# A change to a kernel

A Trainium2 kernel in raw Bass. Each change is traced through the code before it is run; then its result is given, and at the end why.

## The inputs

From the reference program:

~~~python
kernel_name = 'mk_seq_postln_d1_jaxref_r2_9bd3cb'
~~~

The reference program's inputs, by name, type and shape:

~~~text
L0_attn_x: float32 [4, 2048, 512]
L0_attn_band_importance: float32 [1, 1024]
L0_attn_Wq: float32 [512, 512]
L0_attn_bq: float32 [512]
L0_attn_Wk: float32 [512, 512]
L0_attn_bk: float32 [512]
L0_attn_Wv: float32 [512, 512]
L0_attn_bv: float32 [512]
L0_attn_Wo: float32 [512, 512]
L0_attn_bo: float32 [512]
L0_attn_gamma: float32 [512]
L0_attn_beta: float32 [512]
L0_ffn_weight: float32 [512, 512]
~~~

## The kernel

This version passes the check below. Parts that the changes do not touch are left out, as marked.

~~~python
from contextlib import ExitStack
import numpy as np
import concourse.bass as bass
from concourse import mybir
ALU = mybir.AluOpType
ACT = mybir.ActivationFunctionType
AX = mybir.AxisListType
F32 = mybir.dt.float32
F32R = mybir.dt.float32r
BF16 = mybir.dt.bfloat16
P = 128
NB, L, D = 4, 2048, 512
NH, HD = 16, 32
LBAND = 1024
TOPK = 3
HG = 4
NG = NH // HG
NS = NB * NG
IC = D // P
QB = 512
NQB = L // QB
NKC = L // P
UNITS = HG * (QB // P) * NQB
SCALE = 1.0 / float(np.sqrt(HD))
LN_EPS = 1e-5
MASKED = -2.0 ** 80
MAGIC = 1.5 * 2.0 ** 23
RMASK, RM0, RSTACK, RALL = 96, 97, 97, 99
PAD, FOUND = -5.0, -7.0
NPB = 6
NSTK = 3 * 16
NBLK = NG * NQB
NSB, NMB = 3, 3
PE_SUMS = [5, 10, 14, 15]
POOL_SUMS = [c for c in range(NKC) if c not in PE_SUMS]
NADD = len(POOL_SUMS) - 1
ADD_OF = {c: max(i - 1, 0) for i, c in enumerate(POOL_SUMS)}
UNIT_CHUNKS = range(1, 14)
NT = L // P
LN1, LN2, LN3 = range(3)
AGE = {LN1: 1, LN2: 2, LN3: 5}
STEPS = NT + AGE[LN3]
NST = 3
KEY_STEP = NT - 1
def unit_places():
    places = {c: [[], [], [], []] for c in range(NKC)}
    for u in range(UNITS):
        c, k = divmod(u * 5 * len(UNIT_CHUNKS) // UNITS, 5)
        places[UNIT_CHUNKS[c]][min(k, 3)].append(u)
    return places
def former_chunk(c):
    if c >= NPB:
        return c - NPB, False
    return max(k for k in range(NKC) if k % NPB == c), True
def block_of(eng, b, i):
    return eng.Fori(b * NBLK + i, b * NBLK + i + 1)
def wait_alone(eng, sem, value, passed):
    eng.wait_ge(sem, value)
    eng.sem_inc(passed, 1)
def step_of(eng, b):
    return eng.Fori(b, b + 1)
def norms_of(s):
    return [k for k in (LN1, LN2, LN3) if 0 <= s - AGE[k] < NT]
def moments_by(s):
    return sum(len(norms_of(r)) for r in range(s + 1))
def stored_by(k, t):
    return len([i for i in range(t) if i % NST == k])
def batch_done(eng, c_st, b, passed):
    for k in range(NST):
        wait_alone(eng, c_st[k], b * (16 * stored_by(k, NT)) + 16 * stored_by(k, NT), passed)
def build(nc, x, xT, wT, bqkv, woT, w_ffn, band, gamma, beta, bo, had, out):
    units_at = unit_places()
    ctxT = nc.dram_tensor("ctxT_dram", (NS, P, L), F32, kind="Internal").ap()
    with ExitStack() as ctx:
        def sb(name, shape, dt=F32):
            return ctx.enter_context(nc.sbuf_tensor(name, shape, dt))
        def sem(name):
            return ctx.enter_context(nc.semaphore(name))
        kst = [sb(f"kst{i}", [P, HG, L], F32R) for i in range(2)]
        qst = [sb(f"qst{i}", [P, HG, QB], F32R) for i in range(2)]
        vst = sb("vst", [P, 2, NKC, P])
# ... lines 82 to 88 left out
        wq = sb("wq", [P, IC, P])
        bias = sb("bias", [P, 3 * NG])
# ... lines 91 to 96 left out
        ident = sb("ident", [P, P])
        identb = sb("identb", [P, P], BF16)
        ones = sb("ones", [P, P])
        hadm = sb("hadm", [P, P])
        ternT = sb("ternT", [P, IC, D], BF16)
        wscale = sb("wscale", [P, D])
        small = sb("small", [P, 64])
        band_buf = vst[0:1].rearrange("p a c d -> p (a c d)")[:, 0:2 * (LBAND + 8)].rearrange("p (a n) -> p a n", a=2)
        stats = sb("stats", [P, 3, 6])
        mv = sb("mv", [P, 3, 2])
        lnv = sb("lnv", [P, 2, 3, 5])
        qsc = sb("qsc", [P, 2, 4])
        eps = sb("eps", [P, 1])
        magic = sb("magic", [P, 1])
        rows = prob[:].rearrange("p a b c -> p (a b) c")
# ... lines 112 to 125 left out
        ps_s = ctx.enter_context(nc.psum_tensor("ps_s", [P, NSB, QB], F32))
        ps_o = ctx.enter_context(nc.psum_tensor("ps_o", [P, QB], F32))
        ps_z = ctx.enter_context(nc.psum_tensor("ps_z", [P, QB], F32))
        ps_m = ctx.enter_context(nc.psum_tensor("ps_m", [P, NMB, QB], F32))
        ps_wo = [ps_s[:, t, :] for t in range(3)]
        ps_ht, ps_qt, ps_h = ps_o[:, :], ps_z[:, :], ps_m[:, 0, :]
        ps_f = [ps_m[:, 1 + t, :] for t in range(2)]
        ps_tern = [ps_s[:, 0, :], ps_s[:, 1, :], ps_s[:, 2, :], ps_m[:, 2, :]]
        wf = rows[:, 0:4, :]
        ternb = rows[:, 4:6, :].rearrange("p a n -> p (a n)").bitcast(BF16).rearrange("p (c n) -> p c n", c=IC)
        neg, diag = rows[:, 6, :], rows[:, 7, :]
        band_row = rows[0:1, 8:10, :].rearrange("p a n -> p (a n)")
        band_all = band_buf[0:1, 0, :]
        band_e, band_e_pad = band_all[:, 0:LBAND], band_all[:, LBAND:]
        band_all2 = band_buf[0:1, 1, :]
        band_s = small[0:1, 16:32]
        qmask = qst[0][0:1].rearrange("p h x -> p (h x)")
        passed = sem("passed")
        band_ld = sem("band_ld")
        wf_ld = sem("wf_ld")
        had_ld = sem("had_ld")
        bias_ld = sem("bias_ld")
        mask_ld = sem("mask_ld")
        wkv_ld = sem("wkv_ld")
        wq_ld = sem("wq_ld")
        xq_ld = sem("xq_ld")
        q_stk = sem("q_stk")
# ... lines 153 to 156 left out
        idf = sem("idf")
# ... lines 158 to 160 left out
        dstep = sem("dstep")
        tern_ok = sem("tern_ok")
        tern_t = sem("tern_t")
        tern_c = sem("tern_c")
        kproj = sem("kproj")
        vproj = sem("vproj")
# ... lines 167 to 169 left out
        v_cp = sem("v_cp")
        q_hi = sem("q_hi")
        q_lo = sem("q_lo")
# ... lines 173 to 177 left out
        mcp = sem("mcp")
# ... lines 179 to 183 left out
        zrec = sem("zrec")
# ... lines 185 to 213 left out
        k_stk = [sem("k_stk0"), sem("k_stk1")]
# ... lines 215 to 220 left out
        def _(sp):
            def batch_of(b, blk):
                return b if blk < NBLK else (b + 1) & (NB - 1)
            def load_x(dst, batch, blk):
                return sp.dma_start(dst, xT.rearrange("(c p) t -> p c t", p=P)[:, :, bass.ds(batch * L + blk * QB, QB)])
            def load_w(dst, which, g):
                return sp.dma_start(dst, wT[which].rearrange("(c p) n -> p c n", p=P)[:, :, g * P:(g + 1) * P])
            def stack(dst, parts, done):
                for r, part in enumerate(parts):
                    sp.dma_start(dst[HD * r:HD * r + HD].bitcast(F32), part.bitcast(F32)).then_inc(done, 16)
            def keys_quarter(stage, b, s, t):
                wait_alone(sp, vproj, stage * NQB + t + 1, passed)
                if t < 2:
                    load_x(xk[:, t], batch_of(b, s * NQB), t + 2).then_inc(xk_ld[t], 16)
                else:
                    load_x(xk[:, t - 2], batch_of(b, (s + 1) * NQB), t - 2).then_inc(xk_ld[t - 2], 16)
                wait_alone(sp, k_hi, stage * NQB + t + 1, passed)
                sp.wait_ge(k_lo, stage * NQB + t + 1)
                stack(kst[s % 2][:, :, t * QB:(t + 1) * QB], (hi[:, t % 2], lo[:, t % 2], hi[:, t % 2]), k_stk[t % 2])
            def keys(stage, b, s):
                for t in range(NQB):
                    keys_quarter(stage, b, s, t)
                next_weights(s)
            def next_weights(s):
                load_w(wkv[:, 0], 1, (s + 1) % NG).then_inc(wkv_ld, 16)
                load_w(wkv[:, 1], 2, (s + 1) % NG).then_inc(wkv_ld, 16)
            def queries(f, b, k):
                sp.wait_ge(q_hi, f + 1)
                sp.wait_ge(q_lo, f + 1)
                stack(qst[k % 2], (hi[:, 0], hi[:, 0], lo[:, 0]), q_stk)
                load_x(xq[:], batch_of(b, k + 1), (k + 1) % NQB).then_inc(xq_ld, 16)
                load_w(wq[:], 0, (k + 1) // NQB % NG).then_inc(wq_ld, 16)
            def maxima(f, k):
                sp.wait_ge(mcp, f + 1)
                for r in range(2):
                    row = qst[k % 2][RM0 + r:RM0 + r + 1].rearrange("p h x -> p (h x)")
                    sp.dma_start(row.bitcast(F32), mrow[HG * NQB * r:HG * NQB * (r + 1), :].bitcast(F32)).then_inc(q_cur, 16)
            def store_context(n, i, stage):
                wait_alone(sp, cbias, n + 2, passed)
                j = i % NQB
                sp.dma_start(ctxT[bass.ds(stage, 1), :, j * QB:(j + 1) * QB].rearrange("s p l -> p (s l)"), obuf[:])\
                    .then_inc(cst, 16)
            def tokens(b, last):
                wait_alone(sp, pv, (b + 1) * (NBLK * NKC) + NKC, passed)
                sp.wait_ge(zdone, (b + 1) * NBLK + 1)
                sp.wait_ge(cst, (b + 1) * (NBLK * 16) + 16)
                sp.dma_start(wo_sb, woT.rearrange("(g p) n -> p g n", p=P)).then_inc(c_par, 16)
                sp.dma_start(gam, gamma.partition_broadcast(P)).then_inc(c_par, 16)
                sp.dma_start(bet, beta.partition_broadcast(P)).then_inc(c_par, 16)
                sp.dma_start(bob, bo.partition_broadcast(P)).then_inc(c_par, 16)
                for t in range(2):
                    sp.wait_ge(k_stk[t], (b * NG + NG + (0 if last else 1)) * (2 * NSTK))
                wait_alone(sp, q_stk, (b * NBLK + NBLK + (0 if last else 2)) * NSTK, passed)
                def load_context(b, t):
                    sp.dma_start(tC[t % 2].rearrange("p (g n) -> p g n", g=NG),
                                 ctxT.rearrange("s p l -> p s l")[:, bass.ds(b * NG, NG), t * P:(t + 1) * P])\
                        .then_inc(c_ldc[t % 2], 16)
                def load_rows(b, t):
                    sp.dma_start(tX[t % 2], x[bass.ds(b * L + t * P, P), :]).then_inc(c_ldx[t % 2], 16)
                def store(b, t):
                    wait_alone(sp, c_o, b * NT + (t + 1), passed)
                    sp.dma_start(out[bass.ds(b * L + t * P, P), :], tO[t % NST]).then_inc(c_st[t % NST], 16)
                for t in range(2):
                    with step_of(sp, b) as bb:
                        load_rows(bb, t)
                        load_context(bb, t)
                for s in range(-1, STEPS):
                    with step_of(sp, b) as bb:
                        if 0 <= s + 1 < NT - 2:
                            wait_alone(sp, c_xg, bb * NT + (s + 2), passed)
                            load_rows(bb, s + 3)
                            wait_alone(sp, c_wo, bb * NT + (s + 2), passed)
                            load_context(bb, s + 3)
                        if 0 <= s - AGE[LN3] < NT:
                            store(bb, s - AGE[LN3])
                        if not last and 0 < s - KEY_STEP <= NQB:
                            keys_quarter(bb * NG + NG + 1, bb, NG + 1, s - KEY_STEP - 1)
                if not last:
                    next_weights(NG + 1)
                batch_done(sp, c_st, b, passed)
            sp.dma_start(rows[0:1, 8:10, :], band.rearrange("a (b n) -> a b n", b=2)).then_inc(band_ld, 16)
            sp.dma_start(rows[:, 0:4, :], w_ffn.rearrange("(c p) n -> p c n", p=P)).then_inc(wf_ld, 16)
            load_w(wkv[:, 0], 1, 0).then_inc(wkv_ld, 16)
            load_w(wkv[:, 1], 2, 0).then_inc(wkv_ld, 16)
            load_w(wq[:], 0, 0).then_inc(wq_ld, 16)
            sp.dma_start(bias[:], bqkv).then_inc(bias_ld, 16)
            load_x(xk[:, 0], 0, 0).then_inc(xk_ld[0], 16)
            load_x(xk[:, 1], 0, 1).then_inc(xk_ld[1], 16)
            load_x(xq[:], 0, 0).then_inc(xq_ld, 16)
            sp.dma_start(hadm[:], had).then_inc(had_ld, 16)
            sp.sem_inc(cst, 16)
            sp.wait_ge(stk_ones, 4)
            sp.wait_ge(mask_ok, 2)
            for par in range(2):
                for h in range(HG):
                    sp.dma_start(kst[par][RMASK:RMASK + 1, h].bitcast(F32), qmask.bitcast(F32)).then_inc(mask_ld, 16)
            sp.wait_ge(mask_ld, 2 * HG * 16)
            keys(0, 0, 0)
            queries(0, 0, 0)
            maxima(0, 0)
            queries(1, 0, 1)
            keys(1, 0, 1)
            def batch(b, last):
                for i in range(NBLK):
                    with block_of(sp, b, i) as n:
                        s = i // NQB
                        if i > 0 and i % NQB == 0 and not (last and i == NBLK - NQB):
                            keys((n >> 2) + 1, (n >> 4) & (NB - 1), s + 1)
                        if not (last and i == NBLK - 1):
                            maxima(n + 1, i + 1)
                        wait_alone(sp, sc, (n + 1) * (HG * NKC), passed)
                        if not (last and i >= NBLK - 2):
                            queries(n + 2, (n >> 4) & (NB - 1), i + 2)
                        store_context(n, i, (n >> 2) & (NS - 1))
                tokens(b, last)
# ... lines 336 to 340 left out
            for t in range(2):
                sp.wait_ge(k_stk[t], NS * (2 * NSTK))
            sp.wait_ge(wkv_ld, (NS + 1) * 32)
            sp.wait_ge(wq_ld, (NS * NQB + 1) * 16)
            sp.wait_ge(xq_ld, (NS * NQB + 1) * 16)
            sp.wait_ge(q_cur, NS * NQB * 32)
# ... lines 347 to 349 left out
        def _(pe):
            def keys_of(stage, t, bank):
                pe.wait_ge(xk_ld[t % 2], stage * 32 + (t // 2 + 1) * 16)
                for c in range(IC):
                    mm = nc.tensor.matmul(bank, wkv[:, 0, c], xk[:, t % 2, c], start=c == 0, stop=c == IC - 1)
                mm.then_inc(kproj, 1)
            def values_of(t, bank):
                for u in range(QB // P):
                    for c in range(IC):
                        mm = nc.tensor.matmul(bank[:, u * P:(u + 1) * P], xk[:, t % 2, c, u * P:(u + 1) * P],
                                              wkv[:, 1, c], start=c == 0, stop=c == IC - 1)
                mm.then_inc(vproj, 1)
            def keys(stage, n=None):
                pe.wait_ge(wkv_ld, (stage + 1) * 32)
                for t in range(NQB):
                    if t > 0:
                        pe.wait_ge(k_lo, stage * NQB + t)
                    elif n is not None:
                        pe.wait_ge(q_lo, n + 2)
                    keys_of(stage, t, ps_m[:, 0, :])
                    if t > 0:
                        pe.wait_ge(v_cp, stage * NQB + t)
                    elif n is not None:
                        pe.wait_ge(mcp, n + 1)
                    values_of(t, ps_m[:, 1, :])
                pe.wait_ge(k_lo, (stage + 1) * NQB)
                pe.wait_ge(v_cp, (stage + 1) * NQB)
            def queries(f):
                pe.wait_ge(wq_ld, (f + 1) * 16)
                pe.wait_ge(xq_ld, (f + 1) * 16)
                for c in range(IC):
                    mm = nc.tensor.matmul(ps_m[:, 0, :], wq[:, c], xq[:, c], start=c == 0, stop=c == IC - 1)
                mm.then_inc(qproj, 1)
            def unit(u, f, k, stage=None):
                if u == 0:
                    pe.wait_ge(q_stk, (f + 1) * NSTK)
                    if stage is not None:
                        for t in range(2):
                            pe.wait_ge(k_stk[t], (stage + 1) * (2 * NSTK))
                elif u >= NMB:
                    pe.wait_ge(mred, f * UNITS + u - NMB + 1)
                m, kb = divmod(u, NQB)
                h, qt = divmod(m, QB // P)
                nc.tensor.matmul(ps_m[:, u % NMB, :], qst[k % 2][0:RSTACK, h, qt * P:(qt + 1) * P],
                                 kst[k // NQB % 2][0:RSTACK, h, kb * QB:(kb + 1) * QB], start=True, stop=True).then_inc(msc, 1)
            def maxima_to_rows(f, first=False):
                if not first:
                    pe.wait_ge(q_cur, f * 32)
                pe.wait_ge(mneg, f + 1)
                nc.tensor.transpose(ps_m[0:2 * HG * NQB, 1, 0:P], msplit[:], ident[:]).then_inc(mtr, 1)
            def score(n, i, c, h, head=False):
                if c == 0 and h == 0:
                    pe.wait_ge(q_cur, (n + 1) * 32)
                if not head or h >= NSB:
                    pe.wait_ge(ex, n * (HG * NKC) + (HG * c + h - NSB + 1))
                nc.tensor.matmul(ps_s[:, (i * HG * NKC + HG * c + h) % NSB, :], kst[i // NQB % 2][0:RALL, h, c * P:(c + 1) * P],
                                 qst[i % 2][0:RALL, h, :], start=True, stop=True).then_inc(sc, 1)
            def column_sums(src, first, last):
                for h in range(HG):
                    mm = nc.tensor.matmul(ps_z[HD * h:HD * h + HD, :], ones[:, 0:HD], src[:, h, :], start=first, stop=last)
                return mm
            def attend(n, i, last):
                for c in range(NKC):
                    for h in range(HG):
                        if c < NKC - 1:
                            score(n, i, c + 1, h)
                        elif i < NBLK - 1:
                            score(n + 1, i + 1, 0, h)
                        for u in () if last and i == NBLK - 1 else units_at[c][h]:
                            unit(u, n + 1, i + 1, (n >> 2) + 1 if i % NQB == NQB - 1 else None)
                    if c == NKC - 2:
                        if not (last and i == NBLK - 1):
                            maxima_to_rows(n + 1)
                        if not (last and i >= NBLK - 2):
                            queries(n + 2)
                    if c == 0:
                        pe.wait_ge(oz_cp, n + 1)
                    pe.wait_ge(ex, n * (HG * NKC) + HG * c + HG)
                    for h in range(HG):
                        mm = nc.tensor.matmul(ps_o[HD * h:HD * h + HD, :], vst[:, i // NQB % 2, c, HD * h:HD * h + HD],
                                              prob[:, c % NPB, h, :], start=c == 0, stop=c == NKC - 1)
                    if c in PE_SUMS:
                        if c == PE_SUMS[0]:
                            pe.wait_ge(zrec, n + 1)
                        mm = column_sums(prob[:, c % NPB], c == PE_SUMS[0], False)
                    mm.then_inc(pv, 1)
                pe.wait_ge(padd, n * NADD + 2 * NADD)
                column_sums(acc, False, True).then_inc(zdone, 1)
            def tokens(b, last):
# ... lines 439 to 442 left out
                for s in range(-1, STEPS):
                    with step_of(pe, b) as bb:
# ... lines 445 to 472 left out
                        if 0 <= t < NT:
# ... lines 474 to 476 left out
                            for c in range(IC):
                                mm = nc.tensor.matmul(ps_f[t % 2], tQT[t % 2][:, c * P:(c + 1) * P], ternT[:, c, :],
                                                      start=c == 0, stop=c == IC - 1)
                            mm.then_inc(c_ffn, 1)
                        t = s - 2
                        if 0 <= t < NT:
# ... lines 483 to 485 left out
                            for c in range(IC):
                                mm = nc.tensor.matmul(ps_h[:, c * P:(c + 1) * P], tHT[t % 2][:, c * P:(c + 1) * P], hadm[:],
                                                      start=True, stop=True)
                            mm.then_inc(c_h, 1)
                        t = s - KEY_STEP
                        if not last and 0 <= t < NQB:
# ... lines 492 to 500 left out
                            else:
                                pe.wait_ge(v_cp, stage * NQB + t)
                            values_of(t, ps_wo[(NT - 2) % 3])
                if not last:
                    pe.wait_ge(k_lo, b * (NG * NQB) + (NG + 2) * NQB)
                    pe.wait_ge(v_cp, b * (NG * NQB) + (NG + 2) * NQB)
            pe.wait_ge(idf, 5)
            pe.wait_ge(had_ld, 16)
            pe.wait_ge(tern_ok, 1)
            for c in range(IC):
                for oc in range(IC):
                    nc.tensor.transpose(ps_tern[c].bitcast(BF16)[:, oc * P:(oc + 1) * P],
                                        ternb[:, oc, c * P:(c + 1) * P], identb[:])
            for oc in range(IC):
                mm = nc.tensor.matmul(ps_o[:, oc * P:(oc + 1) * P], ones[:], diag[:, oc * P:(oc + 1) * P], start=True, stop=True)
            mm.then_inc(tern_t, 1)
            pe.wait_ge(mask_ld, 2 * HG * 16)
            pe.wait_ge(tern_c, 5)
            pe.sem_inc(pv, NKC)
            pe.sem_inc(zdone, 1)
            keys(0)
            queries(0)
            for u in range(UNITS):
                unit(u, 0, 0, 0)
            maxima_to_rows(0, first=True)
            queries(1)
            keys(1, 0)
            def batch(b, last):
                for i in range(NBLK):
                    with block_of(pe, b, i) as n:
                        if i == 0:
                            for h in range(HG):
                                score(n, 0, 0, h, head=True)
                        if i > 0 and i % NQB == 0 and not (last and i == NBLK - NQB):
                            keys((n >> 2) + 1, n)
                        attend(n, i, last)
                tokens(b, last)
                batch_done(pe, c_st, b, passed)
            with pe.Fori(0, NB - 1) as b:
                batch(b, False)
            batch(NB - 1, True)
        @block.scalar
        def _(act):
            def bias_of(which, s):
                g = s % NG
                return bias[:, which * NG + g:which * NG + g + 1]
            def keys_of(stage, s, t, bank):
                act.wait_ge(kproj, stage * NQB + t + 1)
                nc.scalar.activation(hi[:, t % 2], bank, ACT.Identity, bias=bias_of(1, s)).then_inc(k_hi, 1)
            def values_of(stage, s, t, bank):
                act.wait_ge(vproj, stage * NQB + t + 1)
                nc.scalar.activation(vst[:, s % 2, t * (QB // P):(t + 1) * (QB // P), :].rearrange("p c d -> p (c d)"),
                                     bank, ACT.Copy).then_inc(v_cp, 1)
            def keys(stage, s, n=None):
                for t in range(NQB):
                    if t == 0 and n is not None:
                        act.wait_ge(q_stk, (n + 2) * NSTK)
                    if t >= 2:
                        act.wait_ge(k_stk[t % 2], stage * (2 * NSTK) + NSTK)
                    keys_of(stage, s, t, ps_m[:, 0, :])
                    values_of(stage, s, t, ps_m[:, 1, :])
            def queries(f, k):
                act.wait_ge(qproj, f + 1)
                nc.scalar.activation(hi[:, 0], ps_m[:, 0, :], ACT.Identity, bias=bias_of(0, k // NQB)).then_inc(q_hi, 1)
            def maxima_rows(f):
                act.wait_ge(mtr, f + 1)
                nc.scalar.activation(mrow[:], ps_m[0:2 * HG * NQB, 1, 0:P], ACT.Copy).then_inc(mcp, 1)
            def exponential(n, i, c, h):
                act.wait_ge(sc, n * (HG * NKC) + HG * c + h + 1)
                if h == 0:
                    k, before = former_chunk(c)
                    act.wait_ge(pv, n * NKC + k + 1 + (0 if before else NKC))
                    if k in POOL_SUMS:
                        act.wait_ge(padd, n * NADD + ADD_OF[k] + 1 + (0 if before else NADD))
                nc.scalar.activation(prob[:, c % NPB, h, :], ps_s[:, (i * HG * NKC + HG * c + h) % NSB, :],
                                     ACT.Exp, scale=SCALE).then_inc(ex, 1)
            def attend(n, i, stage, last):
                for c in range(1, NKC):
                    for h in range(HG):
                        exponential(n, i, c, h)
                        if c == NKC - 1 and h == 1 and not (last and i == NBLK - 1):
                            maxima_rows(n + 1)
                if i % NQB == 0 and not (last and i == NBLK - NQB):
                    act.wait_ge(k_stk[0], (stage + 2) * (2 * NSTK))
                if not (last and i >= NBLK - 2):
                    queries(n + 2, i + 2)
                if i < NBLK - 1:
                    for h in range(HG):
                        exponential(n + 1, i + 1, 0, h)
                act.wait_ge(pv, n * NKC + 2 * NKC)
                act.wait_ge(cst, (n + 1) * 16)
                nc.scalar.activation(obuf[:], ps_o[:], ACT.Copy).then_inc(oz_cp, 1)
            def tokens(b, last):
                for s in range(STEPS):
                    with step_of(act, b) as bb:
                        norms = norms_of(s)
                        if norms:
                            cols = slice(norms[0], norms[-1] + 1)
                            act.wait_ge(c_mv, bb * (3 * NT) + moments_by(s))
                            nc.scalar.activation(lnv[:, s % 2, cols, 0], mv[:, cols, 1], ACT.Sqrt, bias=eps[:]).then_inc(c_sd, 1)
                        t = s - AGE[LN2]
                        if 0 <= t < NT:
                            act.wait_ge(c_rs, bb * (STEPS - 1) + s)
                            nc.scalar.activation(tY[t % 4], tY[t % 4], ACT.Identity, scale=lnv[:, s % 2, LN2, 1:2],
                                                 bias=lnv[:, s % 2, LN2, 4:5]).then_inc(c_x1, 1)
                        t = s - AGE[LN3]
                        if 0 <= t < NT:
                            act.wait_ge(c_rs, bb * (STEPS - 1) + s)
                            nc.scalar.activation(tO[t % NST], tO[t % NST], ACT.Identity, scale=lnv[:, s % 2, LN3, 1:2],
                                                 bias=lnv[:, s % 2, LN3, 4:5]).then_inc(c_o, 1)
                        t = s - KEY_STEP - 1
                        if not last and 0 <= t < NQB:
                            stage = bb * NG + (NG + 1)
                            if t < 2:
                                act.wait_ge(c_wo, bb * NT + NT)
                            else:
                                act.wait_ge(k_stk[t % 2], stage * (2 * NSTK) + NSTK)
                            keys_of(stage, NG + 1, t, ps_wo[(NT - 3) % 3])
                        t = s - 3
                        if 0 <= t < NT:
                            act.wait_ge(c_sc, bb * NT + (t + 1))
                            nc.scalar.activation(tQ, ps_h, ACT.Identity, scale=qsc[:, t % 2, 2:3], bias=magic[:]).then_inc(c_q1, 1)
                            if t >= 2:
                                act.wait_ge(c_qt, bb * NT + (t - 1))
                            act.wait_ge(c_q1, bb * NT + (t + 1))
                            nc.scalar.activation(tQB[t % 2], tQ, ACT.Copy, bias=-MAGIC).then_inc(c_q, 1)
                            if t >= 2:
                                act.wait_ge(c_ffn, bb * NT + (t - 1))
                            act.wait_ge(c_qt, bb * NT + (t + 1))
                            nc.scalar.activation(tQT[t % 2], ps_qt.bitcast(BF16)[:, 0:D], ACT.Copy).then_inc(c_qtc, 1)
                        t = s - 2
                        if 0 <= t < NT:
                            if t >= 2:
                                act.wait_ge(c_h, bb * NT + (t - 1))
                            act.wait_ge(c_wt, bb * NT + (t + 1))
                            nc.scalar.activation(tHT[t % 2], ps_ht, ACT.Copy).then_inc(c_wtc, 1)
                        t = s - KEY_STEP - 1
                        if not last and 0 <= t < NQB:
                            values_of(bb * NG + (NG + 1), NG + 1, t, ps_wo[(NT - 2) % 3])
            act.sem_inc(oz_cp, 1)
            act.wait_ge(cst_ok, 2)
            act.wait_ge(band_mx, 1)
            nc.scalar.activation(band_e, band_row, ACT.Exp, bias=band_s[:, 0:1], accum_out=band_s[:, 1:2]).then_inc(band_ex, 1)
            act.wait_ge(bias_ld, 16)
            keys(0, 0)
            act.wait_ge(k_stk[0], 2 * NSTK)
            queries(0, 0)
            maxima_rows(0)
            queries(1, 1)
            keys(1, 1, 0)
            def batch(b, last):
                for i in range(NBLK):
                    with block_of(act, b, i) as n:
                        if i == 0:
                            for h in range(HG):
                                exponential(n, 0, 0, h)
                        if i > 0 and i % NQB == 0 and not (last and i == NBLK - NQB):
                            keys((n >> 2) + 1, i // NQB + 1, n)
                        attend(n, i, n >> 2, last)
                tokens(b, last)
                batch_done(act, c_st, b, passed)
            with act.Fori(0, NB - 1) as b:
                batch(b, False)
            batch(NB - 1, True)
        @block.vector
        def _(dve):
            def bias_of(which, s):
                g = s % NG
                return bias[:, which * NG + g:which * NG + g + 1]
            def low_part(dst, high, which, s, bank=ps_m[:, 0, :]):
                return nc.vector.scalar_tensor_tensor(out=dst, in0=bank, scalar=bias_of(which, s),
                                                      in1=high.bitcast(F32), op0=ALU.add, op1=ALU.subtract)
            def keys(stage, s, n=None):
                for t in range(NQB):
                    if t == 0 and n is not None:
                        dve.wait_ge(q_stk, (n + 2) * NSTK)
                    dve.wait_ge(k_hi, stage * NQB + t + 1)
                    if t >= 2:
                        dve.wait_ge(k_stk[t % 2], stage * (2 * NSTK) + NSTK)
                    low_part(lo[:, t % 2], hi[:, t % 2], 1, s).then_inc(k_lo, 1)
            def queries(f, k):
                dve.wait_ge(q_hi, f + 1)
                low_part(lo[:, 0], hi[:, 0], 0, k // NQB).then_inc(q_lo, 1)
            def maxima(f):
                for u in range(UNITS):
                    dve.wait_ge(msc, f * UNITS + u + 1)
                    m, kb = divmod(u, NQB)
                    nc.vector.tensor_reduce(umax[:, m, kb:kb + 1], ps_m[:, u % NMB, :], AX.X, ALU.max).then_inc(mred, 1)
                dve.wait_ge(mred, (f + 1) * UNITS)
                nc.vector.tensor_reduce(msplit[:, 0:HG * NQB].bitcast(F32R), umax[:], AX.X, ALU.max, negate=True)
                nc.vector.tensor_reduce(mpair[:, 0], umax[:], AX.X, ALU.max, negate=True)
                nc.vector.tensor_reduce(mpair[:, 1].bitcast(F32R), umax[:], AX.X, ALU.max).then_inc(mstep, 1)
                dve.wait_ge(mstep, f + 1)
                nc.vector.tensor_reduce(msplit[:, HG * NQB:], mpair[:].rearrange("p a m -> p m a"), AX.X, ALU.add).then_inc(mneg, 1)
            def inverse_sums(n):
                dve.wait_ge(cbias, n + 1)
                dve.wait_ge(zdone, n + 2)
                nc.vector.reciprocal(zinv[:], ps_z[:]).then_inc(zrec, 1)
            def tokens(b, last):
                wait_alone(dve, c_par, (b + 1) * 64, passed)
                marks = [0]
                total = 5 * (STEPS - 1) + 4 * NT
                for s in range(STEPS):
                    with step_of(dve, b) as bb:
                        def mark(ins):
                            marks[0] += 1
                            ins.then_inc(c_dve, 1)
                        def own():
                            dve.wait_ge(c_dve, bb * total + marks[0])
# ... lines 710 to 763 left out
                        if 0 <= y < NT:
                            dve.wait_ge(c_xg, bb * NT + (y + 1))
                            dve.wait_ge(c_ng, bb * NT + (y + 1))
                            nc.vector.scalar_tensor_tensor(out=tY[y % 4], in0=ps_wo[y % 3], scalar=lnv[:, s % 2, LN1, 1:2],
                                                           in1=tXG[y % 3], op0=ALU.mult, op1=ALU.add).then_inc(c_y, 1)
                        if s < NT:
                            dve.wait_ge(c_wo, bb * NT + (s + 1))
# ... lines 771 to 782 left out
            done = [0]
            def step(ins):
                done[0] += 1
                ins.then_inc(dstep, 1)
                dve.wait_ge(dstep, done[0])
            dve.wait_ge(band_ld, 16)
            nc.vector.tensor_reduce(band_s[:, 0:1], band_row, AX.X, ALU.max, negate=True).then_inc(band_mx, 1)
            step(nc.vector.memset(band_e_pad, PAD))
            dve.wait_ge(band_ex, 1)
            step(nc.vector.reciprocal(band_s[:, 2:3], band_s[:, 1:2]))
            step(nc.vector.tensor_scalar(band_e, band_e, band_s[:, 2:3], None, ALU.mult))
            step(nc.vector.max(band_s[:, 8:16], band_all))
            step(nc.vector.memset(band_s[:, 8 + TOPK:16], PAD))
            step(nc.vector.match_replace(out=band_all2, in_to_replace=band_s[:, 8:16], in_values=band_all, imm_value=FOUND))
            nc.vector.tensor_scalar(qmask[:, 0:LBAND], band_all2[:, 0:LBAND], FOUND, MASKED, ALU.is_equal, ALU.mult)\
                .then_inc(mask_ok, 1)
            dve.wait_ge(wf_ld, 16)
            step(nc.vector.tensor_reduce(small[:, 0:IC], wf, AX.X, ALU.add, apply_absolute_value=True))
            step(nc.vector.tensor_scalar(small[:, 0:IC], small[:, 0:IC], 1.0 / D, 1e-5, ALU.mult, ALU.max))
            step(nc.vector.tensor_scalar(small[:, 4:4 + IC], small[:, 0:IC], 0.5, None, ALU.mult))
            step(nc.vector.tensor_scalar(small[:, 8:8 + IC], small[:, 0:IC], -0.5, None, ALU.mult))
            dve.wait_ge(idf, 5)
            for oc in range(IC):
                step(nc.vector.tensor_scalar(neg, wf[:, oc], small[:, 8 + oc:9 + oc], None, ALU.is_lt))
                step(nc.vector.scalar_tensor_tensor(out=ternb[:, oc], in0=wf[:, oc], scalar=small[:, 4 + oc:5 + oc], in1=neg,
                                                    op0=ALU.is_gt, op1=ALU.subtract))
                ins = nc.vector.tensor_scalar(diag[:, oc * P:(oc + 1) * P], ident[:], small[:, oc:oc + 1], None, ALU.mult)
                if oc < IC - 1:
                    step(ins)
            ins.then_inc(tern_ok, 1)
            dve.wait_ge(tern_t, 1)
            for c in range(IC):
                nc.vector.tensor_copy(ternT[:, c, :], ps_tern[c].bitcast(BF16)[:, 0:D]).then_inc(tern_c, 1)
            nc.vector.tensor_copy(wscale[:], ps_o[:]).then_inc(tern_c, 1)
            dve.wait_ge(bias_ld, 16)
            dve.sem_inc(zrec, 1)
            keys(0, 0)
            queries(0, 0)
            maxima(0)
            queries(1, 1)
            keys(1, 1, 0)
            def batch(b, last):
                for i in range(NBLK):
                    with block_of(dve, b, i) as n:
                        if i > 0 and i % NQB == 0 and not (last and i == NBLK - NQB):
                            keys((n >> 2) + 1, i // NQB + 1, n)
                        if not (last and i == NBLK - 1):
                            maxima(n + 1)
                        if not (last and i >= NBLK - 2):
                            queries(n + 2, i + 2)
                        inverse_sums(n)
                tokens(b, last)
                batch_done(dve, c_st, b, passed)
# ... lines 836 to 839 left out
        def _(pool):
            def normalise(n, i):
                pool.wait_ge(oz_cp, n + 2)
                pool.wait_ge(zrec, n + 2)
                nc.gpsimd.tensor_tensor(obuf[:], obuf[:], zinv[:], ALU.mult).then_inc(cnorm, 1)
                wait_alone(pool, cnorm, n + 1, passed)
                g = 2 * NG + i // NQB
                nc.gpsimd.tensor_scalar(obuf[:], obuf[:], 1.0, bias[:, g:g + 1], ALU.mult, ALU.add).then_inc(cbias, 1)
            def attend(n):
                for k in range(NADD):
                    c = POOL_SUMS[k + 1]
                    pool.wait_ge(ex, n * (HG * NKC) + HG * c + HG)
                    if k == 0:
                        pool.wait_ge(zdone, n + 1)
                        a = prob[:, POOL_SUMS[0] % NPB]
                    else:
                        pool.wait_ge(padd, n * NADD + NADD + k)
                        a = acc[:]
                    nc.gpsimd.tensor_tensor(acc[:], a, prob[:, c % NPB], ALU.add).then_inc(padd, 1)
            def tokens(b, last):
                wait_alone(pool, c_par, (b + 1) * 64, passed)
                def butterfly(b, t):
                    src, dst, half = tY[t % 4], tH[t % 2], D // 2
                    pool.wait_ge(c_x1, b * NT + (t + 1))
                    nc.gpsimd.tensor_tensor(tB[:, 0:half], src[:, 0:half], src[:, half:], ALU.add).then_inc(c_bf, 1)
                    nc.gpsimd.tensor_tensor(tB[:, half:], src[:, 0:half], src[:, half:], ALU.subtract).then_inc(c_bf, 1)
                    sv = tB.rearrange("p (a b n) -> p a b n", a=2, b=2)
                    dv = dst.rearrange("p (a b n) -> p a b n", a=2, b=2)
                    if t >= 2:
                        pool.wait_ge(c_wt, b * NT + (t - 1))
                    pool.wait_ge(c_bf, b * (NT * 3) + (t * 3 + 2))
                    nc.gpsimd.tensor_tensor(dv[:, :, 0, :], sv[:, :, 0, :], sv[:, :, 1, :], ALU.add).then_inc(c_bf, 1)
                    pool.wait_ge(c_bf, b * (NT * 3) + (t * 3 + 3))
                    nc.gpsimd.tensor_tensor(dv[:, :, 1, :], sv[:, :, 0, :], sv[:, :, 1, :], ALU.subtract).then_inc(c_w, 1)
                for s in range(-1, STEPS):
                    with step_of(pool, b) as bb:
                        t = s + 1
                        if t < NT:
                            pool.wait_ge(c_ldx[t % 2], bb * (NT // 2 * 16) + (t // 2 + 1) * 16)
                            if t >= 2:
                                pool.wait_ge(c_wo, bb * NT + (t - 1))
                            nc.gpsimd.tensor_tensor(tXB[t % 2], tX[t % 2], bob, ALU.add).then_inc(c_xb, 1)
                            if t >= 3:
                                pool.wait_ge(c_y, bb * NT + (t - 2))
                            pool.wait_ge(c_xb, bb * NT + (t + 1))
                            nc.gpsimd.tensor_tensor(tXG[t % 3], tX[t % 2], bet, ALU.add).then_inc(c_xg, 1)
                        t = s - AGE[LN2]
                        if 0 <= t < NT:
                            butterfly(bb, t)
# ... lines 889 to 911 left out
            def batch(b, last):
                for i in range(NBLK):
                    with block_of(pool, b, i) as n:
                        if i > 0:
                            normalise(n - 1, i - 1)
                        attend(n)
                        if i == NBLK - 1:
                            normalise(n, i)
                tokens(b, last)
                batch_done(pool, c_st, b, passed)
# ... lines 922 to 924 left out
def kernel(L0_attn_x, L0_attn_band_importance, L0_attn_Wq, L0_attn_bq, L0_attn_Wk, L0_attn_bk, L0_attn_Wv, L0_attn_bv,
# ... lines 926 to 933 left out
    def interleave(a):
        return a.reshape(-1, NG, HG, HD).transpose(0, 1, 3, 2).reshape(a.shape)
    wq, wk, wv = (np.asarray(w).T for w in (L0_attn_Wq, L0_attn_Wk, L0_attn_Wv))
# ... lines 937 to 951 left out
    args = [nc.dram_tensor(k, v.shape, mybir.dt.from_np(v.dtype), kind="ExternalInput").ap() for k, v in arrays.items()]
    out = nc.dram_tensor("out_dram", (NB * L, D), F32, kind="ExternalOutput").ap()
# ... lines 954 to 957 left out
~~~

## The check

Each version is built for the chip and then run in the instruction-level simulator with its race detector on. The run must end, and the outputs must be finite and agree with the reference within bounds. A version can fail by a data race, a semaphore race, a deadlock, NaN or inf, wrong values, a read of memory that it has not written, or a refusal by the build. The simulator fills memory that was never written with NaN and refuses most reads of bytes that still belong to an earlier tile. The race detector takes semaphore waits and drains, with what follows from them, as order. Queue order serves between TensorE's matmuls and transposes, except in the row-tile case below; on another engine it does not order a compute instruction's write after an earlier compute instruction's read, whatever the distance. It also counts as data races, when nothing orders them, two engines on one PSUM bank and 32-partition quadrant, reads included; two matmuls from different row tiles of one tiling mode into one bank and quadrant; and two Pool instructions in which different Q7 cores both read or both write the same 16 partitions, the cores being counted from each operand's start partition. A wait on an engine's compute instruction covers its earlier compute instructions. Most reads of SBUF or PSUM bytes last written under another tensor's name are refused, padding included.

## Change 1, to the kernel above

~~~diff
--- before.py
+++ after.py
@@ -101,7 +101,6 @@
         ternT = sb("ternT", [P, IC, D], BF16)
         wscale = sb("wscale", [P, D])
         small = sb("small", [P, 64])
-        band_buf = vst[0:1].rearrange("p a c d -> p (a c d)")[:, 0:2 * (LBAND + 8)].rearrange("p (a n) -> p a n", a=2)
         stats = sb("stats", [P, 3, 6])
         mv = sb("mv", [P, 3, 2])
         lnv = sb("lnv", [P, 2, 3, 5])
@@ -135,6 +134,7 @@
         ternb = rows[:, 4:6, :].rearrange("p a n -> p (a n)").bitcast(BF16).rearrange("p (c n) -> p c n", c=IC)
         neg, diag = rows[:, 6, :], rows[:, 7, :]
         band_row = rows[0:1, 8:10, :].rearrange("p a n -> p (a n)")
+        band_buf = rows[0:1, 10:15, :].rearrange("p a n -> p (a n)")[:, 0:2 * (LBAND + 8)].rearrange("p (a n) -> p a n", a=2)
         band_all = band_buf[0:1, 0, :]
         band_e, band_e_pad = band_all[:, 0:LBAND], band_all[:, LBAND:]
         band_all2 = band_buf[0:1, 1, :]
@@ -299,27 +299,27 @@
                     next_weights(NG + 1)
                 batch_done(sp, c_st, b, passed)
             sp.dma_start(rows[0:1, 8:10, :], band.rearrange("a (b n) -> a b n", b=2)).then_inc(band_ld, 16)
-            sp.dma_start(rows[:, 0:4, :], w_ffn.rearrange("(c p) n -> p c n", p=P)).then_inc(wf_ld, 16)
+            sp.dma_start(bias[:], bqkv).then_inc(bias_ld, 16)
             load_w(wkv[:, 0], 1, 0).then_inc(wkv_ld, 16)
             load_w(wkv[:, 1], 2, 0).then_inc(wkv_ld, 16)
-            load_w(wq[:], 0, 0).then_inc(wq_ld, 16)
-            sp.dma_start(bias[:], bqkv).then_inc(bias_ld, 16)
             load_x(xk[:, 0], 0, 0).then_inc(xk_ld[0], 16)
             load_x(xk[:, 1], 0, 1).then_inc(xk_ld[1], 16)
+            sp.dma_start(rows[:, 0:4, :], w_ffn.rearrange("(c p) n -> p c n", p=P)).then_inc(wf_ld, 16)
+            load_w(wq[:], 0, 0).then_inc(wq_ld, 16)
             load_x(xq[:], 0, 0).then_inc(xq_ld, 16)
             sp.dma_start(hadm[:], had).then_inc(had_ld, 16)
             sp.sem_inc(cst, 16)
+            keys(0, 0, 0)
             sp.wait_ge(stk_ones, 4)
             sp.wait_ge(mask_ok, 2)
             for par in range(2):
                 for h in range(HG):
                     sp.dma_start(kst[par][RMASK:RMASK + 1, h].bitcast(F32), qmask.bitcast(F32)).then_inc(mask_ld, 16)
             sp.wait_ge(mask_ld, 2 * HG * 16)
-            keys(0, 0, 0)
             queries(0, 0, 0)
+            keys(1, 0, 1)
+            queries(1, 0, 1)
             maxima(0, 0)
-            queries(1, 0, 1)
-            keys(1, 0, 1)
             def batch(b, last):
                 for i in range(NBLK):
                     with block_of(sp, b, i) as n:
@@ -359,18 +359,18 @@
                         mm = nc.tensor.matmul(bank[:, u * P:(u + 1) * P], xk[:, t % 2, c, u * P:(u + 1) * P],
                                               wkv[:, 1, c], start=c == 0, stop=c == IC - 1)
                 mm.then_inc(vproj, 1)
-            def keys(stage, n=None):
+            def keys(stage, q=None, m=None):
                 pe.wait_ge(wkv_ld, (stage + 1) * 32)
                 for t in range(NQB):
                     if t > 0:
                         pe.wait_ge(k_lo, stage * NQB + t)
-                    elif n is not None:
-                        pe.wait_ge(q_lo, n + 2)
+                    elif q is not None:
+                        pe.wait_ge(q_lo, q)
                     keys_of(stage, t, ps_m[:, 0, :])
                     if t > 0:
                         pe.wait_ge(v_cp, stage * NQB + t)
-                    elif n is not None:
-                        pe.wait_ge(mcp, n + 1)
+                    elif m is not None:
+                        pe.wait_ge(mcp, m)
                     values_of(t, ps_m[:, 1, :])
                 pe.wait_ge(k_lo, (stage + 1) * NQB)
                 pe.wait_ge(v_cp, (stage + 1) * NQB)
@@ -504,27 +504,31 @@
                 if not last:
                     pe.wait_ge(k_lo, b * (NG * NQB) + (NG + 2) * NQB)
                     pe.wait_ge(v_cp, b * (NG * NQB) + (NG + 2) * NQB)
-            pe.wait_ge(idf, 5)
-            pe.wait_ge(had_ld, 16)
-            pe.wait_ge(tern_ok, 1)
-            for c in range(IC):
+            def ternary():
+                pe.wait_ge(idf, 5)
+                pe.wait_ge(tern_ok, 1)
+                for c in range(IC):
+                    for oc in range(IC):
+                        nc.tensor.transpose(ps_tern[c].bitcast(BF16)[:, oc * P:(oc + 1) * P],
+                                            ternb[:, oc, c * P:(c + 1) * P], identb[:])
                 for oc in range(IC):
-                    nc.tensor.transpose(ps_tern[c].bitcast(BF16)[:, oc * P:(oc + 1) * P],
-                                        ternb[:, oc, c * P:(c + 1) * P], identb[:])
-            for oc in range(IC):
-                mm = nc.tensor.matmul(ps_o[:, oc * P:(oc + 1) * P], ones[:], diag[:, oc * P:(oc + 1) * P], start=True, stop=True)
-            mm.then_inc(tern_t, 1)
-            pe.wait_ge(mask_ld, 2 * HG * 16)
-            pe.wait_ge(tern_c, 5)
+                    mm = nc.tensor.matmul(ps_o[:, oc * P:(oc + 1) * P], ones[:], diag[:, oc * P:(oc + 1) * P],
+                                          start=True, stop=True)
+                mm.then_inc(tern_t, 1)
             pe.sem_inc(pv, NKC)
             pe.sem_inc(zdone, 1)
             keys(0)
             queries(0)
+            keys(1, 1)
+            queries(1)
+            ternary()
+            pe.wait_ge(had_ld, 16)
+            pe.wait_ge(mask_ld, 2 * HG * 16)
+            pe.wait_ge(tern_c, 5)
+            pe.wait_ge(q_lo, 2)
             for u in range(UNITS):
                 unit(u, 0, 0, 0)
             maxima_to_rows(0, first=True)
-            queries(1)
-            keys(1, 0)
             def batch(b, last):
                 for i in range(NBLK):
                     with block_of(pe, b, i) as n:
@@ -532,7 +536,7 @@
                             for h in range(HG):
                                 score(n, 0, 0, h, head=True)
                         if i > 0 and i % NQB == 0 and not (last and i == NBLK - NQB):
-                            keys((n >> 2) + 1, n)
+                            keys((n >> 2) + 1, n + 2, n + 1)
                         attend(n, i, last)
                 tokens(b, last)
                 batch_done(pe, c_st, b, passed)
@@ -551,10 +555,10 @@
                 act.wait_ge(vproj, stage * NQB + t + 1)
                 nc.scalar.activation(vst[:, s % 2, t * (QB // P):(t + 1) * (QB // P), :].rearrange("p c d -> p (c d)"),
                                      bank, ACT.Copy).then_inc(v_cp, 1)
-            def keys(stage, s, n=None):
+            def keys(stage, s, q=None):
                 for t in range(NQB):
-                    if t == 0 and n is not None:
-                        act.wait_ge(q_stk, (n + 2) * NSTK)
+                    if t == 0 and q is not None:
+                        act.wait_ge(q_stk, q * NSTK)
                     if t >= 2:
                         act.wait_ge(k_stk[t % 2], stage * (2 * NSTK) + NSTK)
                     keys_of(stage, s, t, ps_m[:, 0, :])
@@ -645,9 +649,10 @@
             keys(0, 0)
             act.wait_ge(k_stk[0], 2 * NSTK)
             queries(0, 0)
+            keys(1, 1, 1)
+            act.wait_ge(k_stk[0], 2 * (2 * NSTK))
+            queries(1, 1)
             maxima_rows(0)
-            queries(1, 1)
-            keys(1, 1, 0)
             def batch(b, last):
                 for i in range(NBLK):
                     with block_of(act, b, i) as n:
@@ -655,7 +660,7 @@
                             for h in range(HG):
                                 exponential(n, 0, 0, h)
                         if i > 0 and i % NQB == 0 and not (last and i == NBLK - NQB):
-                            keys((n >> 2) + 1, i // NQB + 1, n)
+                            keys((n >> 2) + 1, i // NQB + 1, n + 2)
                         attend(n, i, n >> 2, last)
                 tokens(b, last)
                 batch_done(act, c_st, b, passed)
@@ -670,14 +675,16 @@
             def low_part(dst, high, which, s, bank=ps_m[:, 0, :]):
                 return nc.vector.scalar_tensor_tensor(out=dst, in0=bank, scalar=bias_of(which, s),
                                                       in1=high.bitcast(F32), op0=ALU.add, op1=ALU.subtract)
-            def keys(stage, s, n=None):
+            def keys(stage, s, q=None, between=None):
                 for t in range(NQB):
-                    if t == 0 and n is not None:
-                        dve.wait_ge(q_stk, (n + 2) * NSTK)
+                    if t == 0 and q is not None:
+                        dve.wait_ge(q_stk, q * NSTK)
                     dve.wait_ge(k_hi, stage * NQB + t + 1)
                     if t >= 2:
                         dve.wait_ge(k_stk[t % 2], stage * (2 * NSTK) + NSTK)
                     low_part(lo[:, t % 2], hi[:, t % 2], 1, s).then_inc(k_lo, 1)
+                    if between is not None:
+                        between(t)
             def queries(f, k):
                 dve.wait_ge(q_hi, f + 1)
                 low_part(lo[:, 0], hi[:, 0], 0, k // NQB).then_inc(q_lo, 1)
@@ -796,36 +803,39 @@
             step(nc.vector.match_replace(out=band_all2, in_to_replace=band_s[:, 8:16], in_values=band_all, imm_value=FOUND))
             nc.vector.tensor_scalar(qmask[:, 0:LBAND], band_all2[:, 0:LBAND], FOUND, MASKED, ALU.is_equal, ALU.mult)\
                 .then_inc(mask_ok, 1)
-            dve.wait_ge(wf_ld, 16)
-            step(nc.vector.tensor_reduce(small[:, 0:IC], wf, AX.X, ALU.add, apply_absolute_value=True))
-            step(nc.vector.tensor_scalar(small[:, 0:IC], small[:, 0:IC], 1.0 / D, 1e-5, ALU.mult, ALU.max))
-            step(nc.vector.tensor_scalar(small[:, 4:4 + IC], small[:, 0:IC], 0.5, None, ALU.mult))
-            step(nc.vector.tensor_scalar(small[:, 8:8 + IC], small[:, 0:IC], -0.5, None, ALU.mult))
-            dve.wait_ge(idf, 5)
-            for oc in range(IC):
-                step(nc.vector.tensor_scalar(neg, wf[:, oc], small[:, 8 + oc:9 + oc], None, ALU.is_lt))
-                step(nc.vector.scalar_tensor_tensor(out=ternb[:, oc], in0=wf[:, oc], scalar=small[:, 4 + oc:5 + oc], in1=neg,
-                                                    op0=ALU.is_gt, op1=ALU.subtract))
-                ins = nc.vector.tensor_scalar(diag[:, oc * P:(oc + 1) * P], ident[:], small[:, oc:oc + 1], None, ALU.mult)
-                if oc < IC - 1:
-                    step(ins)
-            ins.then_inc(tern_ok, 1)
+            def ternary(t):
+                if t == 0:
+                    dve.wait_ge(wf_ld, 16)
+                    step(nc.vector.tensor_reduce(small[:, 0:IC], wf, AX.X, ALU.add, apply_absolute_value=True))
+                    step(nc.vector.tensor_scalar(small[:, 0:IC], small[:, 0:IC], 1.0 / D, 1e-5, ALU.mult, ALU.max))
+                    step(nc.vector.tensor_scalar(small[:, 4:4 + IC], small[:, 0:IC], 0.5, None, ALU.mult))
+                    step(nc.vector.tensor_scalar(small[:, 8:8 + IC], small[:, 0:IC], -0.5, None, ALU.mult))
+                    dve.wait_ge(idf, 5)
+                for oc in ((), (0, 1), (2,), (3,))[t]:
+                    step(nc.vector.tensor_scalar(neg, wf[:, oc], small[:, 8 + oc:9 + oc], None, ALU.is_lt))
+                    step(nc.vector.scalar_tensor_tensor(out=ternb[:, oc], in0=wf[:, oc], scalar=small[:, 4 + oc:5 + oc], in1=neg,
+                                                        op0=ALU.is_gt, op1=ALU.subtract))
+                    ins = nc.vector.tensor_scalar(diag[:, oc * P:(oc + 1) * P], ident[:], small[:, oc:oc + 1], None, ALU.mult)
+                    if oc < IC - 1:
+                        step(ins)
+                    else:
+                        ins.then_inc(tern_ok, 1)
+            dve.wait_ge(bias_ld, 16)
+            dve.sem_inc(zrec, 1)
+            keys(0, 0, between=ternary)
+            queries(0, 0)
+            keys(1, 1, 1)
+            queries(1, 1)
             dve.wait_ge(tern_t, 1)
             for c in range(IC):
                 nc.vector.tensor_copy(ternT[:, c, :], ps_tern[c].bitcast(BF16)[:, 0:D]).then_inc(tern_c, 1)
             nc.vector.tensor_copy(wscale[:], ps_o[:]).then_inc(tern_c, 1)
-            dve.wait_ge(bias_ld, 16)
-            dve.sem_inc(zrec, 1)
-            keys(0, 0)
-            queries(0, 0)
             maxima(0)
-            queries(1, 1)
-            keys(1, 1, 0)
             def batch(b, last):
                 for i in range(NBLK):
                     with block_of(dve, b, i) as n:
                         if i > 0 and i % NQB == 0 and not (last and i == NBLK - NQB):
-                            keys((n >> 2) + 1, i // NQB + 1, n)
+                            keys((n >> 2) + 1, i // NQB + 1, n + 2)
                         if not (last and i == NBLK - 1):
                             maxima(n + 1)
                         if not (last and i >= NBLK - 2):
~~~

### Trace

1. The hunks in order.
 - `band_buf` leaves `vst[0:1]` and becomes `rows[0:1, 10:15, :]`, inside `prob`.
 - SP prologue: loads reordered. `keys(0, 0, 0)` moves ahead of the `stk_ones`/`mask_ok` waits, and the order becomes queries(0), keys(1), queries(1), maxima(0).
 - PE `keys` takes separate `q_lo` and `mcp` targets. The ternary transposes become `ternary()`, run after queries(1). Units and `maxima_to_rows(0)` come last. The loop call passes n + 2 and n + 1.
 - ACT `keys` takes `q`. The prologue becomes keys(1, 1, 1), a `k_stk[0]` wait, queries(1, 1), maxima_rows(0).
 - DVE `keys` takes `q` and `between`. Ternary work is threaded through stage 0, PSUM copies come after queries(1), and maxima(0) comes last.

2. Band buffer. `rows` has 6*4 = 24 rows of 512. Rows 10:15 hold 2560 values and 2*(1024+8) = 2064 are needed. wf is 0:4, ternb 4:6, neg 6, diag 7, band_row 8:10, so nothing overlaps. Does an exponential overwrite it too early? Rows 8:15 belong to prob chunks 2 and 3. Their first write follows a score, which follows PE's `mask_ld` >= 128, which follows SP's `mask_ok` wait and so DVE's last band instruction. ACT's band Exp is ahead of that through `band_ex`. The move also frees `vst` for early values_of copies. Closed.

3. Mask and qst[0]. `qmask` lives in `qst[0]` partition 0. SP waits `mask_ld` >= 128 before queries(0) stacks into qst[0]. keys(0) stacks into kst[0] partitions 0..95, while the mask row is 96. The producers of `stk_ones` are left out; the printed names put its rows at 96 and above, but this is not shown.

4. Start-up progress. DVE raises `mask_ok` before keys(0,0). `wf_ld` is issued by SP before its keys(0), so ternary(0) on DVE can proceed. PE t=1 waits `k_lo` 1 and `v_cp` 1, both produced without PE's later work. PE keys(1,1) waits `wkv_ld` 64, supplied by next_weights(0), and `q_lo` 1. ACT stage 1 waits `q_stk` 48, from queries(0), which needs only `q_hi`/`q_lo` 1 and the mask. DVE's `tern_t` wait comes after queries(1), and PE reaches ternary() after its queries(1) matmuls. No cycle appears.

5. PSUM. ps_m[0] goes queries(0), then keys(1) after `q_lo` 1, queries(1) after `k_lo` 8, units after `q_lo` 2. ps_m[1] is free after `v_cp` 8. ps_tern uses ps_s and ps_m[2]; units wait `tern_c` 5. maxima_to_rows(0) writes ps_m[1] after `mneg` 1. The first unit of f=1 follows score c=0, which waits `q_cur` 32 and thereby `mcp` 1. Closed for banks.

6. Ternary sources on DVE. `neg`, `ternb` and `small` go through step(), each waiting on `dstep`. The three lists cover oc 0,1 then 2 then 3, and `tern_ok` rises once at oc 3. `diag` for oc 3 carries `tern_ok`, so PE sees all of it. wf in prob rows 0:4 is overwritten only after scores, behind `tern_c` 5. Closed.

7. hi/lo slot 0. Stage 0 stacks t=0 and t=2 read hi[:,0]. ACT waits `k_stk[0]` >= 96 before queries(0) overwrites it. The query stack reads hi[:,0], and ACT waits `q_stk` >= 48 at stage 1 t=0. After stage 1, `k_stk[0]` >= 192 guards queries(1). DVE's lo[:,0] writes follow `q_hi` or `k_hi`, raised after those ACT waits. Closed.

8. hi/lo slot 1. Stage 0 stacks t=1 and t=3 read hi[:,1] and lo[:,1]. At t=3 ACT waits `k_stk[1]` >= 48, covering the t=1 stack. The t=3 stack brings `k_stk[1]` to 96. Which wait for 96 precedes stage 1, t=1, when ACT again writes `hi[:, t % 2]` = hi[:,1]?
 - In ACT keys the guard is `if t >= 2`, so t=1 has none. At t=0 it waits only `q_stk` 48.
 - ACT's own waits between are `k_stk[0]` 96, `qproj` 1, `q_stk` 48, `kproj` 5, `vproj` 5, `kproj` 6.
 - Before the change, unit(0,0,0,0) on PE waited both `k_stk[t]` >= 96 ahead of `msc`, then `mneg`, `mtr`, and ACT's maxima_rows(0) waited `mtr` before keys(1). That chain supplied the missing wait. The units now stand after PE's keys(1).

9. Other routes to that 96.
 - SP waits `mask_ld`, `q_hi`, `q_lo`, `vproj` and `k_hi`, never `k_stk` here.
 - PE keys(1,1) waits `wkv_ld` 64, `xk_ld[0]` 48, `q_lo` 1, then `k_lo` 5, `v_cp` 5, `xk_ld[1]` 48.
 - The xk loads for stage 1 t=1 are issued ahead of the stage 0 t=3 stack, in the same quarter.
 - DVE waits `q_stk` 48 and `k_hi` 6.
 - `mask_ld`, `wkv_ld` and `q_stk` DMAs are issued after the t=3 stack on the same SP queue. Under "Two DMAs through the same engine are not ordered", the Trainium skill says placement on a queue does not order completion, and only the DMA's own full semaphore shows that it finished. A later DMA's completion therefore does not finish the t=3 reads for the detector.
 
 So ACT's hi[:,1] write at stage 1 t=1, and DVE's lo[:,1] write after it, are unordered with the three-part stack of stage 0 t=3.

10. Does the same gap open in the loop? At i=4 PE keys follows block 3, whose u=0 for the next block waits both `k_stk` at the stage's full count before its maxima, and ACT passes maxima_rows before its next keys. The gap is confined to the prologue.

11. Could it be a semaphore race instead? Stage 1 t=3 waits `k_stk[1]` >= 144, which is every increment so far (48+48+48), so it is unambiguous. PE's later wait for 96 comes after that 144. The fault stays a memory one. Finite wrong keys would need the stack to be very late.

12. Weighing. Space, banks, mask and progress hold on the printed lines. The removed ordering through the units leaves hi[:,1]/lo[:,1] rewritten with no wait on `k_stk[1]` 96, on every schedule. The remaining doubt is whether the detector grants same-queue DMA order. The forecast is a data race, in the prologue at the second quarter of stage 1.

Verdict before the run: it fails with a data race (chance of passing: 14 in 100).

### Result

The version passed the check. It also gave the right result on a Trainium2 chip.

## Why change 1 passed

A near version failed with a data race:

~~~text
RaceCondition: Single-core race (core 0)
WRITE(vst) without proper synchronization with prior op READ(vst) which is DVE instruction #7, but this WRITE is only synchronized with DVE instructions through #1.
Prior Instruction I-32065 : DVE MatchReplace wait:S[dstep]>=5 out=[dt.float32@vst_set+1032:[[4096, 1], [1, 1032]]] in=[dt.float32@small_set+24:[[64, 1], [1, 8]], dt.float32@vst_set:[[4096, 1], [1, 1032]]] imm_value=-7.0  update:S[dstep]++1
Current Instruction I-21819 : ACT Activation wait:S[vproj]>=1 out=[dt.float32@vst_set:[[4096, 128], [1, 512]]] in=[dt.float32@ps_m_set+512:[[1536, 128], [1, 512]], 0, 1, 0] func=ActivationFunctionType.Copy  update:S[v_cp]++1
~~~

From that version to this one:

~~~diff
--- before.py
+++ after.py
@@ -102,5 +102,4 @@
         wscale = sb("wscale", [P, D])
         small = sb("small", [P, 64])
-        band_buf = vst[0:1].rearrange("p a c d -> p (a c d)")[:, 0:2 * (LBAND + 8)].rearrange("p (a n) -> p a n", a=2)
         stats = sb("stats", [P, 3, 6])
         mv = sb("mv", [P, 3, 2])
@@ -136,4 +135,5 @@
         neg, diag = rows[:, 6, :], rows[:, 7, :]
         band_row = rows[0:1, 8:10, :].rearrange("p a n -> p (a n)")
+        band_buf = rows[0:1, 10:15, :].rearrange("p a n -> p (a n)")[:, 0:2 * (LBAND + 8)].rearrange("p (a n) -> p a n", a=2)
         band_all = band_buf[0:1, 0, :]
         band_e, band_e_pad = band_all[:, 0:LBAND], band_all[:, LBAND:]
~~~

The near version breaks where `band_buf` still lies in `vst[0:1]`. Its message pairs DVE instruction #7, the MatchReplace waiting `dstep` >= 5 and reading `vst`, with ACT's first value copy (`vproj` >= 1). ACT is ordered after DVE only through #1, the reduce that raises `band_mx`.

In the original kernel PE passed `pe.wait_ge(mask_ld, 2 * HG * 16)` and `pe.wait_ge(tern_c, 5)` before `keys(0)`. So `vproj`, and the `vst` copy behind it, followed all band work. The change moves both waits after `queries(1)`, which leaves the early copy uncovered.

Putting `band_buf` in `rows[0:1, 10:15, :]` removes the overlap: 2064 of 2560 values, in prob chunks 2 and 3. The first exponentials there follow scores, which follow PE's `mask_ld` wait, SP's `mask_ok` wait and the last band instruction.

The other reuse, `hi[:, 1]` and `lo[:, 1]` at stage 1, is held by `act.wait_ge(q_stk, q * NSTK)` and the DVE twin, both at 48. The query stack is issued on the SP queue after the stage 0 t=3 stack. The Trainium skill says a completed later descriptor means an earlier one on that engine's queue has finished reading. Each DMA of either stack reads 128 partitions and writes 32, so by its rule each uses 16 engines. That the detector credits this order is likely; the pass is consistent with it.

The trace in hindsight. Step 9 went wrong. It said "A later DMA's completion therefore does not finish the t=3 reads for the detector". The DMA section it cites denies order for earlier writes but states that earlier reads are finished. The stack only reads `hi[:, 1]` and `lo[:, 1]`; the new ACT and DVE writes need just those reads done, and `q_stk` >= 48 counts three later stack DMAs in full. Checking the direction of the hazard, and that both stacks split over the same 16 engines, would have closed it.

Step 8 listed `q_stk` 48 among ACT's waits and passed over what it implies. Step 12 then called the gap present "on every schedule" while admitting doubt about queue order.

Step 2 reached the right closure for `band_buf` but gave the `vst` overlap only one sentence. It did not name the removal of PE's `mask_ld` and `tern_c` waits before `keys(0)`, which made the move necessary.

To carry over. When a prologue is reordered and a staging buffer is rewritten after a DMA out of it, ask whether only the DMA's reads must be finished: a full wait on a later DMA of the same queue, spread over the same engines, covers those reads. When waits move later, list every aliased scratch buffer they used to protect.
